# A change to a kernel

A Trainium2 kernel in Tile. Each change is traced through the code before it is run; then its result is given, and at the end why.

## The inputs

From the reference program:

~~~python
kernel_name = 'mk_adaln_d1_jaxref_r4_bd6188'
_drawn_inputs = setup_inputs
def setup_inputs(seed: int=0):
    np.random.seed(seed)
    _w = jnp.asarray
    def _L0_attn_setup():
        import jax, jax.numpy as jnp
        import numpy as np
        D_MODEL = 256
        N_HEADS = 16
        SEQ_LEN = 512
        BATCH = 4
        D_HEAD = D_MODEL // N_HEADS
        key = jax.random.key(seed)
        ks = jax.random.split(key, 5)
        s = 1.0 / np.sqrt(D_MODEL)
        x = jax.random.normal(ks[0], (BATCH, SEQ_LEN, D_MODEL), dtype=jnp.float32)
        W_qkv = jax.random.uniform(ks[1], (3 * D_MODEL, D_MODEL), jnp.float32, -s, s)
        b_qkv = jax.random.uniform(ks[2], (3 * D_MODEL,), jnp.float32, -s, s)
        W_o = jax.random.uniform(ks[3], (D_MODEL, D_MODEL), jnp.float32, -s, s)
        b_o = jax.random.uniform(ks[4], (D_MODEL,), jnp.float32, -s, s)
        return {'x': x, 'W_qkv': W_qkv, 'b_qkv': b_qkv, 'W_o': W_o, 'b_o': b_o}
    _L0_attn_in = _L0_attn_setup()
    def _L0_ffn_setup():
        import jax, jax.numpy as jnp
        import numpy as np
        D_MODEL, D_FF, N_EXPERTS, TOP_K = (256, 512, 8, 2)
        B, S = (2, 512)
        key = jax.random.key(seed)
        k1, k2, k3, k4 = jax.random.split(key, 4)
        scale = 0.02
        return {'x': jax.random.normal(k1, (B, S, D_MODEL), dtype=jnp.float32), 'gate_w': jax.random.normal(k2, (D_MODEL, N_EXPERTS), dtype=jnp.float32) * scale, 'w1': jax.random.normal(k3, (N_EXPERTS, D_MODEL, D_FF), dtype=jnp.float32) * scale, 'w2': jax.random.normal(k4, (N_EXPERTS, D_FF, D_MODEL), dtype=jnp.float32) * scale}
    _L0_ffn_in = _L0_ffn_setup()
    _L0_c = _w((lambda *s: np.random.randn(*s).astype(np.float32) * 0.05)(4, 256))
    _L0_wmod = _w((lambda *s: np.random.randn(*s).astype(np.float32) * 0.05)(256, 6 * 256) * 256 ** (-0.5))
    _d = {'L0_attn_x': _L0_attn_in['x'], 'L0_attn_W_qkv': _L0_attn_in['W_qkv'], 'L0_attn_b_qkv': _L0_attn_in['b_qkv'], 'L0_attn_W_o': _L0_attn_in['W_o'], 'L0_attn_b_o': _L0_attn_in['b_o'], 'L0_ffn_gate_w': _L0_ffn_in['gate_w'], 'L0_ffn_w1': _L0_ffn_in['w1'], 'L0_ffn_w2': _L0_ffn_in['w2'], 'L0_c': _L0_c, 'L0_wmod': _L0_wmod}
    _x0 = _d['L0_attn_x']
    _d['L0_attn_x'] = jax.random.normal(jax.random.fold_in(jax.random.key(seed), 1), (4, 1024, 256), dtype=_x0.dtype)
    del _x0
    return _d
def setup_inputs(seed=0):
    import zlib
    import numpy as np
    out = dict(_drawn_inputs(seed))
    spreads = {}
    factors = {'L0_attn_W_qkv': 7.467,
     'L0_attn_b_qkv': 8.0,
     'L0_attn_W_o': 5.903,
     'L0_attn_b_o': 21.513,
     'L0_ffn_gate_w': 4.912,
     'L0_ffn_w1': 4.274,
     'L0_ffn_w2': 4.233,
     'L0_c': 3.062,
     'L0_wmod': 3.011}
    for name, (base, spread) in spreads.items():
        noise = np.random.default_rng([zlib.crc32(name.encode()), seed]).standard_normal(out[name].shape)
        drawn = base * np.exp(spread * noise) if base else spread * noise
        out[name] = jnp.asarray(drawn.astype(out[name].dtype))
    for name, factor in factors.items():
        out[name] = (out[name] * factor).astype(out[name].dtype)
    return out
~~~

## The kernel

This version passes the check below. Parts that the changes do not touch are left out, as marked.

~~~python
from collections import deque
from contextlib import ExitStack
import concourse.bass as bass
import concourse.tile as tile
from concourse import mybir
# ... lines 6 to 15 stand in the diff
H = 16
DH = D // H
HW = 32
NQD = H * HW // P
# ... lines 20 to 25 stand in the diff
def layer_norm_stats(nc, pool, x_b, eps, tag):
    nt = x_b.shape[1]
    mv = pool.tile([P, nt, 2], F32, tag=f"mv{tag}", name=f"mv{tag}")
    for t in range(nt):
        st = pool.tile([P, 6], F32, tag=f"st{tag}", name=f"st{tag}")
        nc.vector.bn_stats(st, x_b[:, t, :])
        nc.vector.bn_aggr(mv[:, t, :], st)
    ve = pool.tile([P, nt], F32, tag=f"ve{tag}", name=f"ve{tag}")
    nc.vector.tensor_scalar(ve, mv[:, :, 1], EPS, None, ALU.add)
    rs = pool.tile([P, nt], F32, tag=f"rs{tag}", name=f"rs{tag}")
    nc.scalar.activation(rs, mv[:, :, 1], AF.Sqrt, bias=eps)
    nc.vector.reciprocal(rs, rs)
    nw = pool.tile([P, nt], F32, tag=f"nw{tag}", name=f"nw{tag}")
    nc.vector.tensor_tensor(nw, rs, rs, ALU.mult)
    nc.vector.tensor_tensor(nw, nw, ve, ALU.mult)
    nc.vector.tensor_scalar(nw, nw, -0.5, 1.5, ALU.mult, ALU.add)
    nc.vector.tensor_tensor(rs, rs, nw, ALU.mult)
    return mv, rs
def normalized(nc, pool, x_b, mv, rs, half, tag):
    xn = pool.tile([P, 4, D], F32, tag=f"xn{tag}", name=f"xn{tag}")
    for i in range(4):
        t = 4 * half + i
        nc.vector.tensor_scalar(
            xn[:, i, :], x_b[:, t, :], mv[:, t, 0:1], rs[:, t : t + 1], ALU.subtract, ALU.mult
        )
    return xn
def transposed(nc, ps, xn, dc, ident, out, scale, bias):
    for i in range(4):
        nc.tensor.transpose(ps[:, i * P : (i + 1) * P], xn[:, i, dc * P : (dc + 1) * P], ident)
    nc.scalar.activation(out, ps, AF.Identity, bias=bias, scale=scale)
@with_exitstack
def adaln_block_kernel(
    ctx: ExitStack,
    tc: tile.TileContext,
    x: bass.AP,
    wq: bass.AP,
    wk: bass.AP,
    wv: bass.AP,
    bq: bass.AP,
    bk: bass.AP,
    bv: bass.AP,
    wo: bass.AP,
# ... lines 68 to 85 stand in the diff
    for h in range(2):
        nc.sync.dma_start(out=xs[0][:, 4 * h : 4 * h + 4, :], in_=x_view[0, :, 4 * h : 4 * h + 4, :])
    ident = ctile([P, P], "ident")
    make_identity(nc, ident)
    sel = ctile([P, 4, HW], "sel")
    nc.gpsimd.memset(sel, 0.0)
    nc.gpsimd.affine_select(
        out=sel, in_=sel, compare_op=ALU.not_equal, fill=1.0, base=-DH,
        pattern=[[-HW, 4], [0, HW]], channel_multiplier=1,
    )
    cmask, kmask = ctile([P, P], "cmask"), ctile([P, P], "kmask")
    for mask, sign in ((cmask, 1), (kmask, -1)):
        nc.gpsimd.memset(mask, 0.0)
        nc.gpsimd.affine_select(
# ... lines 100 to 119 stand in the diff
    ) as sps:
        sc = sp.tile([P, NDC, B], F32, name="sc")
        nc.scalar.dma_start(out=sc, in_=cT.rearrange("(c p) b -> p c b", p=P))
        wm = sp.tile([P, NDC, 6 * D], F32, name="wm")
        nc.scalar.dma_start(out=wm, in_=wmod.rearrange("(c p) n -> p c n", p=P))
        nc.scalar.activation(sc, sc, AF.Silu)
        ps_m = sps.tile([P, 12, B], F32, name="ps_m")
        for n in range(12):
            for dc in range(NDC):
                nc.tensor.matmul(
                    ps_m[:, n, :], wm[:, dc, n * P : (n + 1) * P], sc[:, dc, :],
                    start=(dc == 0), stop=(dc == NDC - 1),
# ... lines 132 to 138 stand in the diff
            ps_g = sps.tile([P, 2, D], F32, name="ps_g")
            for i, j in enumerate((2, 5)):
                for dc in range(NDC):
                    nc.tensor.matmul(
                        ps_g[:, i, :], scb[:, dc, b, :], wm[:, dc, j * D : (j + 1) * D],
                        start=(dc == 0), stop=(dc == NDC - 1),
                    )
            g = sp2.tile([P, 2, D], F32, name="g")
            nc.scalar.copy(g, ps_g)
            sg = sp2.tile([P, 2, D], F32, name="sg")
            nc.vector.tensor_scalar(sg, g, 0.0, 2.0, ALU.is_ge, ALU.mult)
# ... lines 150 to 155 stand in the diff
        onp = pool("onp", 6)
        nrm = pool("nrm", 2)
# ... lines 158 to 164 stand in the diff
        mdp = pool("mdp", 3)
        ps_sc = pool("ps_sc", 3, space=PSUM)
        ps_av = pool("ps_av", 1, space=PSUM)
        ps_mi = pool("ps_mi", 1, space=PSUM)
        def load(ap_in, shape, name, eng=nc.sync):
            t = apool.tile(shape, F32, tag=name, name=name)
            eng.dma_start(out=t, in_=ap_in)
            return t
        wq_s = load(wq.rearrange("(c p) n -> p c n", p=P), [P, NDC, NQD * P], "wq_s")
        wk_s = load(wk.rearrange("(c p) n -> p c n", p=P), [P, NDC, NQD * P], "wk_s")
        wv_s = load(wv.rearrange("(c p) n -> p c n", p=P), [P, NDC, D], "wv_s")
        bq_s = load(bq, [P, NQD], "bq_s", nc.scalar)
        bk_s = load(bk, [P, NQD], "bk_s", nc.scalar)
        bv_s = load(bv.partition_broadcast(P), [P, D], "bv_s", nc.scalar)
        for b in range(1, B):
            nc.sync.dma_start(out=xs[b], in_=x_view[b])
        wo_s = load(wo.rearrange("(q p) n -> p q n", p=P), [P, NQD, D], "wo_s")
        nc.sync.dma_start(out=gw, in_=gate_w.rearrange("(c p) e -> p c e", p=P))
        vaug = [apool.tile([P, NT, H, HW], F32, tag=f"vaug{i}", name=f"vaug{i}") for i in range(2)]
        for v in vaug:
            nc.gpsimd.memset(v[:, :, :, DH:HW], 1.0)
        st = {}
        def misc(early=False):
            if early:
                return ps_sc.tile([P, 2, 512], F32, tag="sc", name="ps_e")[:, 0, :]
            return ps_mi.tile([P, 512], F32, tag="mi", name="ps_mi")
        def ln_pieces(b, early=False):
            def begin():
                st["ln", b] = layer_norm_stats(nc, small, xs[b], eps, "a")
                st["hT", b] = htp.tile([P, NDC, T], F32, tag="hT", name="hT")
            def piece(half, dc):
                def run():
                    if dc == 0:
                        st["xn", b] = normalized(nc, xnp, xs[b], *st["ln", b], half, "a")
                    transposed(
                        nc, misc(early), st["xn", b], dc, ident,
                        st["hT", b][:, dc, half * 512 : (half + 1) * 512],
                        scale1[:, dc, b : b + 1], modT[:, dc, b : b + 1],
                    )
                return run
            return [begin] + [piece(h, dc) for h in range(NH) for dc in range(NDC)]
        def v_pieces(b, early=False):
            def piece(t):
                def run():
                    ps = misc(early)
                    for dc in range(NDC):
                        nc.tensor.matmul(
                            ps[:, 0:D], st["hT", b][:, dc, t * P : (t + 1) * P], wv_s[:, dc, :],
                            start=(dc == 0), stop=(dc == NDC - 1),
                        )
                    nc.vector.tensor_tensor(
                        vaug[b % 2][:, t, :, 0:DH],
                        ps[:, 0:D].rearrange("p (h d) -> p h d", d=DH),
                        bv_s.rearrange("p (h d) -> p h d", d=DH),
                        ALU.add,
                    )
                return run
            return [piece(t) for t in range(NT)]
        def qk_pieces(u, early=False):
            b, qd = divmod(u, NQD)
            def piece(which, half):
                def run():
                    if (which, u) not in st:
                        st[which, u] = qkp.tile([P, T], F32, tag=which, name=which)
                    w = wq_s if which == "qT" else wk_s
                    cols = slice(half * 512, (half + 1) * 512)
                    ps = misc(early)
                    for dc in range(NDC):
                        nc.tensor.matmul(
                            ps, w[:, dc, qd * P : (qd + 1) * P], st["hT", b][:, dc, cols],
                            start=(dc == 0), stop=(dc == NDC - 1),
                        )
                    if which == "qT":
                        nc.vector.tensor_scalar(
                            st[which, u][:, cols], ps, bq_s[:, qd : qd + 1], SCALE, ALU.add, ALU.mult
                        )
                    else:
                        nc.scalar.activation(
                            st[which, u][:, cols], ps, AF.Identity, bias=bk_s[:, qd : qd + 1], scale=1.0
                        )
                return run
            return [piece(w, half) for half in range(NH) for w in ("qT", "kT")]
        m_steps = [(qt, kb) for qt in range(NT) for kb in range(qt // 4 + 1)]
        def m_step(u, i):
            qt, kb = m_steps[i]
            last = kb == qt // 4
            n = (qt % 4 + 1) * P if last else 512
            qT, kT = st["qT", u], st["kT", u]
            for pr in range(2):
                if kb == 0:
                    md = mdp.tile([P, 2, P + 2], F32, tag=f"md{pr}", name=f"md{pr}")
                    st["md", pr] = md, 0
                md, have = st["md", pr]
                ps = ps_sc.tile([P, 2, 512], F32, tag="sc", name="ps_max")
                for jj in range(2):
                    r = HW * (2 * pr + jj)
                    nc.tensor.matmul(
                        ps[:, jj, 0:n], qT[r : r + DH, qt * P : (qt + 1) * P],
                        kT[r : r + DH, kb * 512 : kb * 512 + n], start=True, stop=True,
                    )
                free = n - P if last else n
                if free:
                    nc.vector.tensor_reduce(md[:, :, P + have], ps[:, :, 0:free], AX.X, ALU.max)
                    have += 1
                    st["md", pr] = md, have
                if last:
# ... lines 271 to 278 left out
        def max_rows(u, half, early=False):
            def run():
                ps = misc(early)
                for i in range(4):
                    nc.tensor.transpose(ps[:, i * P : (i + 1) * P], negmax[half][:, i, :], ident)
                q = st["qT", u][:, half * 512 : (half + 1) * 512]
                nc.vector.tensor_tensor(q, q, ps, ALU.add)
            return run
        s_steps = [(qb, kt) for qb in range(NH) for kt in range(4 * qb + 4)]
        def s_step(u, i):
# ... lines 289 to 291 left out
            qT, kT = st["qT", u], st["kT", u]
            pts = []
            for pr in range(2):
                ps = ps_sc.tile([P, 2, 512], F32, tag="sc", name="ps_s")
                for jj in range(2):
                    r = HW * (2 * pr + jj)
                    nc.tensor.matmul(
                        ps[:, jj, 0:n], kT[r : r + DH + 1, kt * P : (kt + 1) * P],
                        qT[r : r + DH + 1, qb * 512 + r0 : (qb + 1) * 512], start=True, stop=True,
                    )
                if kt >= 4 * qb:
                    nc.vector.tensor_tensor(
                        ps[:, :, 0:P], ps[:, :, 0:P], kmask.unsqueeze(1).to_broadcast([P, 2, P]), ALU.add
                    )
                pt = pp.tile([P, 2, 512], F32, tag="pt", name="pt")
                nc.scalar.activation(pt[:, :, 0:n], ps[:, :, 0:n], AF.Exp)
                pts.append(pt)
            return u, qb, kt, r0, pts
        def av_step(u, qb, kt, r0, pts):
            b, qd = divmod(u, NQD)
            if kt == 0:
                st["av"] = ps_av.tile([P, 512], F32, tag="av", name="av")
            av = st["av"]
# ... lines 315 to 323 left out
            def run():
                if ("on", u) not in st:
                    st["on", u] = onp.tile([P, T], F32, tag="on", name="on")
                ps = misc()
                nc.tensor.matmul(ps, sel.rearrange("p j i -> p (j i)"), ot, start=True, stop=True)
                rec = nrm.tile([P, 512], F32, tag="rec", name="rec")
                nc.vector.reciprocal(rec, ps)
                nc.vector.tensor_tensor(st["on", u][:, qb * 512 : (qb + 1) * 512], ot, rec, ALU.mult)
            return run
        def gated_wo(b):
            def run():
                st["wg", b] = wgp.tile([P, NQD, D], F32, tag="wg", name="wg")
                nc.gpsimd.tensor_tensor(
                    st["wg", b], wo_s, gates[:, b, 0:1, :].to_broadcast([P, NQD, D]), ALU.mult
                )
            return run
        def wo_pieces(b):
            def piece(t):
                def run():
                    ps = misc()
                    for qd in range(NQD):
                        nc.tensor.matmul(
                            ps[:, 0:D], st["on", NQD * b + qd][:, t * P : (t + 1) * P], st["wg", b][:, qd, :],
                            start=(qd == 0), stop=(qd == NQD - 1),
                        )
                    nc.vector.tensor_tensor(xs[b][:, t, :], xs[b][:, t, :], ps[:, 0:D], ALU.add)
                return run
            return [piece(t) for t in range(NT)]
        for f in ln_pieces(0, True) + qk_pieces(0, True) + v_pieces(0, True) + qk_pieces(1, True):
            f()
        for i in range(len(m_steps)):
            m_step(0, i)
        max_rows(0, 0, True)()
        NU = B * NQD
        todo = deque([max_rows(0, 1)])
        pending = None
        def finish(av):
            run = av_step(*av)
            if run is not None:
                todo.appendleft(run)
        for u in range(NU):
            b, qd = divmod(u, NQD)
            if qd == 0 and b + 1 < B:
                todo.extend(ln_pieces(b + 1))
            if qd < 2 and b > 0:
                todo.extend(wo_pieces(b - 1)[4 * qd : 4 * qd + 4])
            if qd == 1 and b + 1 < B:
                todo.extend(v_pieces(b + 1))
            if qd == 2:
                todo.append(gated_wo(b))
            if u + 2 < NU:
                todo.extend(qk_pieces(u + 2))
            for i in range(len(s_steps)):
                now = s_step(u, i)
                if u + 1 < NU:
                    m_step(u + 1, i)
                    if m_steps[i][0] == 4 and m_steps[i][1] == 0:
                        todo.appendleft(max_rows(u + 1, 0))
                if pending is not None:
                    finish(pending)
                pending = now
                for _ in range(-(-len(todo) // (len(s_steps) - i))):
                    todo.popleft()()
            if u + 1 < NU:
                todo.appendleft(max_rows(u + 1, 1))
        finish(pending)
        todo.extend(wo_pieces(B - 1))
        while todo:
            todo.popleft()()
# ... lines 393 to 444 stand in the diff
            nc.vector.tensor_tensor(gt, other, own, ALU.is_gt)
            nc.vector.tensor_tensor(eq, other, own, ALU.is_equal)
            nc.vector.tensor_tensor(eq, eq, lower.unsqueeze(1).to_broadcast([P, NT, E, E]), ALU.mult)
            nc.vector.tensor_tensor(gt, gt, eq, ALU.add)
            rank = tmp("rank", [P, NT, E])
            nc.vector.tensor_reduce(rank, gt, AX.X, ALU.add)
            sels, tops = [], []
            for k in range(2):
                s = tmp(f"sel{k}", [P, NT, E])
                nc.vector.tensor_scalar(s, rank, float(k), None, ALU.is_equal)
                pr = tmp(f"pr{k}", [P, NT, E])
                nc.vector.tensor_tensor(pr, s, lg, ALU.mult)
                top = tmp(f"top{k}", [P, NT])
# ... lines 458 to 526 stand in the diff
    from concourse.bass_utils import run_bass_kernel_spmd
    a = {k[3:]: np.asarray(v) for k, v in inputs.items()}
    def by_head(m):
        padded = np.zeros((H, HW, m.shape[1]), m.dtype)
        padded[:, :DH] = m.reshape(H, DH, -1)
        return padded
    w_qkv, b_qkv = a["attn_W_qkv"], a["attn_b_qkv"][:, None]
    bk = by_head(b_qkv[D : 2 * D])
    bk[:, DH] = 1.0
    wo = by_head(np.ascontiguousarray(a["attn_W_o"].T))
    wo[0, DH] = a["attn_b_o"]
    laid = {
        "x": a["attn_x"],
        "wq": by_head(w_qkv[:D]).reshape(H * HW, D).T,
        "wk": by_head(w_qkv[D : 2 * D]).reshape(H * HW, D).T,
        "wv": w_qkv[2 * D :].T,
        "bq": by_head(b_qkv[:D]).reshape(NQD, P).T,
        "bk": bk.reshape(NQD, P).T,
        "bv": a["attn_b_qkv"][2 * D :],
        "wo": wo.reshape(H * HW, D),
# ... lines 547 to 554 stand in the diff
    for name, v in laid.items():
        v = np.ascontiguousarray(v)
        arrays[f"in_{name}_dram"] = v
        args.append(
            nc.dram_tensor(f"in_{name}_dram", v.shape, mybir.dt.from_np(v.dtype), kind="ExternalInput").ap()
        )
    args.append(nc.dram_tensor("out_0_dram", laid["x"].shape, F32, kind="ExternalOutput").ap())
    with tile.TileContext(nc) as tc:
        adaln_block_kernel(tc, *args)
    r = run_bass_kernel_spmd(nc, [arrays], core_ids=[0])
    return r.results[0]["out_0_dram"]
~~~

## The check

Each version is built for the chip and then run in the instruction-level simulator with its race detector on. The run must end, and the outputs must be finite and agree with the reference within bounds. A version can fail by a data race, a semaphore race, a deadlock, NaN or inf, wrong values, a read of memory that it has not written, or a refusal by the build. The simulator fills memory that was never written with NaN and refuses most reads of bytes that still belong to an earlier tile. Tile gives a tile its slot at its first write; tiles of one tag take their slots in the order in which the code first writes them, while other ready work may be reordered; a deadlock over slots is found when the kernel is built. The race detector takes semaphore waits and drains, with what follows from them, as order. Queue order serves between TensorE's matmuls and transposes, except in the row-tile case below; on another engine it does not order a compute instruction's write after an earlier compute instruction's read, whatever the distance. It also counts as data races, when nothing orders them, two engines on one PSUM bank and 32-partition quadrant, reads included; two matmuls from different row tiles of one tiling mode into one bank and quadrant; and two Pool instructions in which different Q7 cores both read or both write the same 16 partitions, the cores being counted from each operand's start partition. A wait on an engine's compute instruction covers its earlier compute instructions. Most reads of SBUF or PSUM bytes last written under another tensor's name are refused, padding included.

## Change 1, to the kernel above

~~~diff
--- before.py
+++ after.py
@@ -6,10 +6,12 @@
 from concourse.masks import make_identity
 from concourse._compat import with_exitstack
 F32 = mybir.dt.float32
+I32 = mybir.dt.int32
 AF = mybir.ActivationFunctionType
 ALU = mybir.AluOpType
 AX = mybir.AxisListType
 PSUM = bass.MemoryType.PSUM
+DRAM = bass.MemoryType.DRAM
 P = 128
 D = 256
 NDC = D // P
@@ -20,6 +22,9 @@
 E = 8
 FF = 512
 NFC = FF // P
+BLK = 256
+FW = 8
+RW = 264
 EPS = 1e-5
 MASKED = -3.0e38
 SCALE = 1.0 / DH**0.5
@@ -68,18 +73,23 @@
     cT: bass.AP,
     wmod: bass.AP,
     gate_w: bass.AP,
-    w1: bass.AP,
-    w2: bass.AP,
+    w12: bass.AP,
     out: bass.AP,
 ):
     nc = tc.nc
     B, T, _ = x.shape
     NT = T // P
     NH = T // 512
+    NTOK = B * T
+    NB = (2 * NTOK - E) // BLK + E
+    JUNK = E * NTOK
     const = ctx.enter_context(tc.tile_pool(name="const", bufs=1))
     xpool = ctx.enter_context(tc.tile_pool(name="xpool", bufs=1))
-    def ctile(shape, name):
-        return const.tile(shape, F32, tag=name, name=name)
+    dram = ctx.enter_context(tc.tile_pool(name="dram", bufs=1, space=DRAM))
+    slots = dram.tile([JUNK + BLK, RW], F32, name="slots")
+    results = dram.tile([2 * NTOK + P * FW, D], F32, name="results")
+    def ctile(shape, name, dtype=F32):
+        return const.tile(shape, dtype, tag=name, name=name)
     xs = [xpool.tile([P, NT, D], F32, tag=f"x{b}", name=f"x{b}") for b in range(B)]
     x_view = x.rearrange("b (t p) d -> b p t d", p=P)
     out_view = out.rearrange("b (t p) d -> b p t d", p=P)
@@ -100,20 +110,44 @@
             out=mask, in_=mask, compare_op=ALU.is_ge, fill=MASKED, base=0,
             pattern=[[-sign, P]], channel_multiplier=sign,
         )
-    lower = ctile([P, E, E], "lower")
-    nc.gpsimd.memset(lower, 1.0)
+    lower, upto = ctile([P, E, E], "lower"), ctile([P, E, E], "upto")
+    for mask, op in ((lower, ALU.is_gt), (upto, ALU.is_ge)):
+        nc.gpsimd.memset(mask, 1.0)
+        nc.gpsimd.affine_select(
+            out=mask, in_=mask, compare_op=op, fill=0.0, base=0,
+            pattern=[[1, E], [-1, E]], channel_multiplier=0,
+        )
+    before, ones = ctile([P, P], "before"), ctile([P, P], "ones")
+    nc.gpsimd.memset(ones, 1.0)
+    nc.gpsimd.memset(before, 1.0)
     nc.gpsimd.affine_select(
-        out=lower, in_=lower, compare_op=ALU.is_gt, fill=0.0, base=0,
-        pattern=[[1, E], [-1, E]], channel_multiplier=0,
+        out=before, in_=before, compare_op=ALU.is_gt, fill=0.0, base=0,
+        pattern=[[1, P]], channel_multiplier=-1,
     )
+    def counted(pattern, name, base=0, channel=0):
+        shape = [P, *(n for _, n in pattern)]
+        i = ctile(shape, name + "_i", I32)
+        nc.gpsimd.iota(i, pattern=pattern, base=base, channel_multiplier=channel)
+        f = ctile(shape, name)
+        nc.gpsimd.tensor_copy(f, i)
+        return i, f
+    goes = [counted([[P, B * NT]], f"goes{k}", k * NTOK, 1)[0] for k in range(2)]
+    ebase = counted([[NTOK, E]], "ebase")[1]
+    steps = counted([[BLK, NTOK // BLK]], "steps")[1]
+    blocks = counted([[1, NB]], "blocks")[1]
+    table = ctile([P, 2, NB], "table", I32)
+    cumt = ctile([P, NT + 1, E], "cumt")
+    nc.gpsimd.memset(cumt, 0.0)
     eps = ctile([P, 1], "eps")
     nc.gpsimd.memset(eps, EPS)
     negmax = [ctile([P, 4, P], f"negmax{i}") for i in range(NH)]
     for t in negmax:
         nc.gpsimd.memset(t, 0.0)
     gates = ctile([P, B, 2, D], "gates")
+    mods2 = ctile([P, B, 2, D], "mods2")
+    top_w = ctile([P, B, 2, NT], "top_w")
     modT = ctile([P, 12, B], "modT")
-    scale1 = ctile([P, 4, B], "scale1")
+    scale1 = ctile([P, 2, B], "scale1")
     gw = ctile([P, NDC, E], "gw")
     with tc.tile_pool(name="setup", bufs=1) as sp, tc.tile_pool(name="setup2", bufs=2) as sp2, tc.tile_pool(
         name="setup_ps", bufs=2, space=PSUM
@@ -132,7 +166,6 @@
                 )
         nc.vector.tensor_copy(modT, ps_m)
         nc.vector.tensor_scalar(scale1[:, 0:2, :], modT[:, 2:4, :], 1.0, None, ALU.add)
-        nc.vector.tensor_scalar(scale1[:, 2:4, :], modT[:, 8:10, :], 1.0, None, ALU.add)
         scb = sp.tile([P, NDC, B, P], F32, name="scb")
         nc.vector.tensor_copy(scb, sc.unsqueeze(3).to_broadcast([P, NDC, B, P]))
         for b in range(B):
@@ -150,6 +183,26 @@
             nc.vector.scalar_tensor_tensor(g, g, -1.0, g, ALU.mult, ALU.max)
             nc.vector.tensor_scalar(g, g, 0.25, None, ALU.max)
             nc.vector.scalar_tensor_tensor(gates[:, b, :, :], sg, -1.0, g, ALU.add, ALU.mult)
+            ps_g = sps.tile([P, 2, D], F32, name="ps_g")
+            for i, j in enumerate((4, 3)):
+                for dc in range(NDC):
+                    nc.tensor.matmul(
+                        ps_g[:, i, :], scb[:, dc, b, :], wm[:, dc, j * D : (j + 1) * D],
+                        start=(dc == 0), stop=(dc == NDC - 1),
+                    )
+            nc.vector.tensor_scalar(mods2[:, b, 0, :], ps_g[:, 0, :], 1.0, None, ALU.add)
+            nc.scalar.copy(mods2[:, b, 1, :], ps_g[:, 1, :])
+    with tc.tile_pool(name="fill", bufs=1) as fp:
+        fill = fp.tile([P, FW, RW], F32, name="fill")
+        nc.gpsimd.memset(fill, 0.0)
+        nc.gpsimd.iota(
+            fill[:, :, D].bitcast(I32), pattern=[[1, FW]], base=2 * NTOK, channel_multiplier=FW
+        )
+        for r in range(0, JUNK + BLK, P * FW):
+            n = min(P, (JUNK + BLK - r) // FW)
+            nc.scalar.dma_start(
+                out=slots[r : r + n * FW, :].rearrange("(p j) d -> p j d", j=FW), in_=fill[0:n]
+            )
     with ExitStack() as actx:
         def pool(name, bufs, **kw):
             return actx.enter_context(tc.tile_pool(name=name, bufs=bufs, **kw))
@@ -158,7 +211,7 @@
         wgp = pool("wgp", 1)
         apool = pool("apool", 1)
         small = pool("small", 3)
-        xnp = pool("xnp", 2)
+        xnp = pool("xnp", 1)
         htp = pool("htp", 2)
         qkp = pool("qkp", 3)
         pp = pool("pp", 4)
@@ -393,52 +446,72 @@
     with ExitStack() as ectx:
         def pool(name, bufs, **kw):
             return ectx.enter_context(tc.tile_pool(name=name, bufs=bufs, **kw))
-        wp = pool("wp", 1)
+        wp = pool("wp", 3)
         rp = pool("rp", 2)
-        xnp = pool("xnp2", 2)
-        htp = pool("htp2", 2)
+        hrp = pool("hrp", 2)
+        h2p = pool("h2p", 2)
+        xbp = pool("xbp", 4)
+        xtp = pool("xtp", 2)
         hp = pool("hp", 3)
-        accp = pool("accp", 2)
-        op = pool("op", 2)
-        ps_h = pool("ps_h", 3, space=PSUM)
-        ps_y = pool("ps_y", 3, space=PSUM)
-        ps_r = pool("ps_r", 2, space=PSUM)
-        w1s, w2s = [], []
-        for e in range(E):
-            w = wp.tile([P, NDC, FF], F32, tag=f"w1_{e}", name=f"w1_{e}")
-            nc.sync.dma_start(out=w, in_=w1[e].rearrange("(c p) f -> p c f", p=P))
-            w1s.append(w)
-            w = wp.tile([P, NFC, D], F32, tag=f"w2_{e}", name=f"w2_{e}")
-            nc.sync.dma_start(out=w, in_=w2[e].rearrange("(c p) d -> p c d", p=P))
-            w2s.append(w)
+        yp = pool("yp", 4)
+        op = pool("op", 3)
+        ps_x = pool("ps_x", 2, space=PSUM)
+        ps_h = pool("ps_h", 4, space=PSUM)
+        ps_y = pool("ps_y", 2, space=PSUM)
+        NJ = BLK // P
         st = {}
-        def ln2_pieces(b):
+        def misc():
+            return ps_x.tile([P, 512], F32, tag="x", name="ps_r")
+        def route_pieces(b):
             def begin():
-                st["ln"] = layer_norm_stats(nc, rp, xs[b], eps, "b")
-                st["hT", b] = htp.tile([P, NDC, T], F32, tag="h2T", name="h2T")
-            def piece(half, dc):
+                st["ln2"] = layer_norm_stats(nc, rp, xs[b], eps, "b")
+                st["hr"] = hrp.tile([P, NT, RW], F32, tag="hr", name="hr")
+                st["lg"] = rp.tile([P, NT, E], F32, tag="lg", name="lg")
+            def rows(half):
+                def run():
+                    mv, rs = st["ln2"]
+                    hr = st["hr"][:, 4 * half : 4 * half + 4, 0:D]
+                    for i in range(4):
+                        t = 4 * half + i
+                        nc.vector.tensor_scalar(
+                            hr[:, i, :], xs[b][:, t, :], mv[:, t, 0:1], rs[:, t : t + 1], ALU.subtract, ALU.mult
+                        )
+                    for i, op in enumerate((ALU.mult, ALU.add)):
+                        nc.gpsimd.tensor_tensor(hr, hr, mods2[:, b, i : i + 1, :].to_broadcast([P, 4, D]), op)
+                return run
+            def turned(half, dc):
                 def run():
                     if dc == 0:
-                        st["xn"] = normalized(nc, xnp, xs[b], *st["ln"], half, "b")
-                    transposed(
-                        nc, ps_r.tile([P, 512], F32, tag="r", name="ps_t"), st["xn"], dc, ident,
-                        st["hT", b][:, dc, half * 512 : (half + 1) * 512],
-                        scale1[:, 2 + dc, b : b + 1], modT[:, 6 + dc, b : b + 1],
-                    )
+                        st["h2T"] = h2p.tile([P, NDC, 512], F32, tag="h2T", name="h2T")
+                    ps = misc()
+                    for i in range(4):
+                        nc.tensor.transpose(
+                            ps[:, i * P : (i + 1) * P], st["hr"][:, 4 * half + i, dc * P : (dc + 1) * P], ident
+                        )
+                    nc.scalar.copy(st["h2T"][:, dc, :], ps)
                 return run
-            return [begin] + [piece(h, dc) for h in range(NH) for dc in range(NDC)] + [lambda: route(b)]
-        def route(b):
-            ps = ps_r.tile([P, NT, E], F32, tag="r", name="ps_l")
-            for t in range(NT):
-                for dc in range(NDC):
-                    nc.tensor.matmul(
-                        ps[:, t, :], st["hT", b][:, dc, t * P : (t + 1) * P], gw[:, dc, :],
-                        start=(dc == 0), stop=(dc == NDC - 1),
-                    )
-            def tmp(name, shape):
-                return rp.tile(shape, F32, tag=name, name=name)
-            lg = tmp("lg", [P, NT, E])
-            nc.vector.tensor_copy(lg, ps)
+            def logits(half):
+                def run():
+                    ps = misc()
+                    for i in range(4):
+                        for dc in range(NDC):
+                            nc.tensor.matmul(
+                                ps[:, i * E : (i + 1) * E], st["h2T"][:, dc, i * P : (i + 1) * P], gw[:, dc, :],
+                                start=(dc == 0), stop=(dc == NDC - 1),
+                            )
+                    nc.vector.tensor_copy(
+                        st["lg"][:, 4 * half : 4 * half + 4, :],
+                        ps[:, 0 : 4 * E].rearrange("p (i e) -> p i e", e=E),
+                    )
+                return run
+            out = [begin]
+            for h in range(NH):
+                out += [rows(h), turned(h, 0), turned(h, 1), logits(h)]
+            return out + [lambda: choose(b), lambda: place(b)] + [lambda k=k: send(b, k) for k in range(2)]
+        def tmp(name, shape, dtype=F32):
+            return rp.tile(shape, dtype, tag=name, name=name)
+        def choose(b):
+            lg = st["lg"]
             other = lg.unsqueeze(2).to_broadcast([P, NT, E, E])
             own = lg.unsqueeze(3).to_broadcast([P, NT, E, E])
             gt, eq = tmp("gt", [P, NT, E, E]), tmp("eq", [P, NT, E, E])
@@ -458,69 +531,161 @@
                 nc.vector.tensor_reduce(top, pr, AX.X, ALU.add)
                 sels.append(s)
                 tops.append(top)
+            st["sels"] = sels
             ex = tmp("ex", [P, NT])
             nc.vector.tensor_tensor(ex, tops[1], tops[0], ALU.subtract)
             nc.scalar.activation(ex, ex, AF.Exp)
-            wa, wb = tmp("wa", [P, NT]), tmp("wb", [P, NT])
+            wa = tmp("wa", [P, NT])
             nc.vector.tensor_scalar(wa, ex, 1.0, None, ALU.add)
-            nc.vector.reciprocal(wa, wa)
-            nc.vector.tensor_tensor(wb, wa, ex, ALU.mult)
-            for s, w in zip(sels, (wa, wb)):
-                nc.vector.tensor_tensor(s, s, w.unsqueeze(2).to_broadcast([P, NT, E]), ALU.mult)
-            comb = tmp("comb", [P, NT, E])
-            nc.vector.tensor_tensor(comb, sels[0], sels[1], ALU.add)
-            st["comb", b] = comb
-        def hidden(b, e, half):
-            hs = hp.tile([P, NFC, 512], F32, tag="hs", name="hs")
-            for fc in range(NFC):
-                ps = ps_h.tile([P, 512], F32, tag="h", name="ps_h")
-                for dc in range(NDC):
-                    nc.tensor.matmul(
-                        ps, w1s[e][:, dc, fc * P : (fc + 1) * P],
-                        st["hT", b][:, dc, half * 512 : (half + 1) * 512],
-                        start=(dc == 0), stop=(dc == NDC - 1),
-                    )
-                nc.scalar.activation(hs[:, fc, :], ps, AF.Silu)
-            return b, e, half, hs
-        def combine(b, e, half, hs):
-            if (e, half) == (0, 0):
-                st["acc", b] = accp.tile([P, NT, D], F32, tag="acc", name="acc")
-            acc, comb = st["acc", b], st["comb", b]
-            if e == E - 1:
-                o = op.tile([P, 4, D], F32, tag="o", name="o")
-            for i in range(4):
-                t = 4 * half + i
-                ps = ps_y.tile([P, D], F32, tag="y", name="ps_y")
+            nc.vector.reciprocal(top_w[:, b, 0, :], wa)
+            nc.vector.tensor_tensor(top_w[:, b, 1, :], top_w[:, b, 0, :], ex, ALU.mult)
+        def place(b):
+            sels = st["sels"]
+            both = tmp("both", [P, NT, E])
+            nc.vector.tensor_tensor(both, sels[0], sels[1], ALU.add)
+            if b > 0:
+                nc.vector.tensor_copy(cumt[:, 0, :], cumt[:, NT, :])
+            for t in range(NT):
+                nc.vector.tensor_tensor(cumt[:, t + 1, :], cumt[:, t, :], both[:, t, :], ALU.add)
+            ps = misc()[:, 0 : NT * E]
+            nc.tensor.matmul(ps, before, both.rearrange("p t e -> p (t e)"), start=True, stop=False)
+            nc.tensor.matmul(ps, ones, cumt[:, 0:NT, :].rearrange("p t e -> p (t e)"), start=False, stop=True)
+            at = tmp("at", [P, NT, E])
+            nc.vector.tensor_tensor(
+                at, ps.rearrange("p (t e) -> p t e", e=E), ebase.unsqueeze(1).to_broadcast([P, NT, E]), ALU.add
+            )
+            slot = tmp("slot", [P, 2, NT])
+            for k in range(2):
+                nc.vector.tensor_tensor(sels[k], sels[k], at, ALU.mult)
+                nc.vector.tensor_reduce(slot[:, k, :], sels[k], AX.X, ALU.add)
+            st["slot"] = tmp("sloti", [P, 2, NT], I32)
+            nc.vector.tensor_copy(st["slot"], slot)
+        def send(b, k):
+            hr = st["hr"]
+            nc.vector.tensor_copy(hr[:, :, D].bitcast(I32), goes[k][:, b * NT : (b + 1) * NT])
+            nc.vector.tensor_copy(hr[:, :, D + 1], top_w[:, b, k, :])
+            for t in range(NT):
+                sent = nc.gpsimd.indirect_dma_start(
+                    out=slots, out_offset=bass.IndirectOffsetOnAxis(ap=st["slot"][:, k, t : t + 1], axis=0),
+                    in_=hr[:, t, :], in_offset=None,
+                ).ins
+                tc.declare_no_dep(sent, group="sent", reason="no two tokens have the same slot")
+                tc.add_to_no_dep_group("sent", sent)
+        for b in range(B):
+            for f in route_pieces(b):
+                f()
+        ps = misc()[:, 0:E]
+        nc.tensor.matmul(ps, ones, cumt[:, NT, :], start=True, stop=True)
+        count = tmp("count", [P, E])
+        nc.vector.tensor_copy(count, ps)
+        n_steps = NTOK // BLK
+        more = tmp("more", [P, E, n_steps])
+        nc.vector.tensor_tensor(
+            more, count.unsqueeze(2).to_broadcast([P, E, n_steps]),
+            steps.unsqueeze(1).to_broadcast([P, E, n_steps]), ALU.is_gt,
+        )
+        nb = tmp("nb", [P, E])
+        nc.vector.tensor_reduce(nb, more, AX.X, ALU.add)
+        ends = tmp("ends", [P, E, E])
+        nc.vector.tensor_tensor(ends, nb.unsqueeze(1).to_broadcast([P, E, E]), upto, ALU.mult)
+        end = tmp("end", [P, E])
+        nc.vector.tensor_reduce(end, ends, AX.X, ALU.add)
+        past = tmp("past", [P, NB, E])
+        nc.vector.tensor_tensor(
+            past, blocks.unsqueeze(2).to_broadcast([P, NB, E]),
+            end.unsqueeze(1).to_broadcast([P, NB, E]), ALU.is_ge,
+        )
+        expert, first = tmp("expert", [P, NB]), tmp("first", [P, NB])
+        nc.vector.tensor_reduce(expert, past, AX.X, ALU.add)
+        nc.vector.tensor_tensor(past, past, nb.unsqueeze(1).to_broadcast([P, NB, E]), ALU.mult)
+        nc.vector.tensor_reduce(first, past, AX.X, ALU.add)
+        nc.vector.tensor_tensor(first, blocks, first, ALU.subtract)
+        nc.vector.tensor_scalar(first, first, float(BLK), None, ALU.mult)
+        live = tmp("live", [P, NB])
+        nc.vector.tensor_scalar(live, expert, float(E), None, ALU.is_lt)
+        nc.vector.tensor_tensor(first, first, live, ALU.mult)
+        nc.vector.scalar_tensor_tensor(first, expert, float(NTOK), first, ALU.mult, ALU.add)
+        nc.vector.tensor_scalar(expert, expert, float(E - 1), None, ALU.min)
+        nc.vector.tensor_copy(table[:, 0, :], expert)
+        nc.vector.tensor_copy(table[:, 1, :], first)
+        def fetch(i):
+            e, r = (
+                nc.values_load(
+                    table[0:1, k, i : i + 1], engines=[mybir.EngineType.SP], min_val=0, max_val=m,
+                    skip_runtime_bounds_check_because="the table is made on the chip",
+                )
+                for k, m in ((0, E - 1), (1, JUNK))
+            )
+            xb = xbp.tile([P, NJ, RW], F32, tag="xb", name="xb")
+            nc.sync.dma_start(out=xb, in_=slots[bass.ds(r, BLK), :].rearrange("(p j) d -> p j d", j=NJ))
+            w = wp.tile([P, NDC * FF + NFC * D], F32, tag="w", name="w")
+            nc.sync.dma_start(out=w, in_=w12[bass.ds(e, 1)].rearrange("a p n -> (a p) n"))
+            return xb, w[:, 0 : NDC * FF].rearrange("p (c f) -> p c f", c=NDC), w[:, NDC * FF :].rearrange(
+                "p (c d) -> p c d", c=NFC
+            )
+        def turned(xb):
+            ps = ps_x.tile([P, NDC, BLK], F32, tag="x", name="ps_x")
+            for dc in range(NDC):
+                for j in range(NJ):
+                    nc.tensor.transpose(ps[:, dc, j * P : (j + 1) * P], xb[:, j, dc * P : (dc + 1) * P], ident)
+            xt = xtp.tile([P, NDC, BLK], F32, tag="xt", name="xt")
+            nc.vector.tensor_copy(xt, ps)
+            return xt
+        def hidden(xt, w):
+            hs = hp.tile([P, NFC, BLK], F32, tag="hs", name="hs")
+            for f2 in range(NFC // 2):
+                ps = ps_h.tile([P, 2, BLK], F32, tag="h", name="ps_h")
+                for k in range(2):
+                    fc = 2 * f2 + k
+                    for dc in range(NDC):
+                        nc.tensor.matmul(
+                            ps[:, k, :], w[:, dc, fc * P : (fc + 1) * P], xt[:, dc, :],
+                            start=(dc == 0), stop=(dc == NDC - 1),
+                        )
+                nc.scalar.activation(hs[:, 2 * f2 : 2 * f2 + 2, :], ps, AF.Silu)
+            return hs
+        def answered(xb, hs, w):
+            ps = ps_y.tile([P, NJ, D], F32, tag="y", name="ps_y")
+            for j in range(NJ):
                 for fc in range(NFC):
                     nc.tensor.matmul(
-                        ps, hs[:, fc, i * P : (i + 1) * P], w2s[e][:, fc, :],
+                        ps[:, j, :], hs[:, fc, j * P : (j + 1) * P], w[:, fc, :],
                         start=(fc == 0), stop=(fc == NFC - 1),
                     )
-                if e == 0:
-                    nc.vector.tensor_scalar(acc[:, t, :], ps, comb[:, t, 0:1], None, ALU.mult)
-                else:
-                    nc.vector.scalar_tensor_tensor(
-                        acc[:, t, :], ps, comb[:, t, e : e + 1], acc[:, t, :], ALU.mult, ALU.add
-                    )
-                if e == E - 1:
-                    nc.gpsimd.tensor_tensor(o[:, i, :], acc[:, t, :], gates[:, b, 1, :], ALU.mult)
-                    nc.gpsimd.tensor_tensor(o[:, i, :], o[:, i, :], xs[b][:, t, :], ALU.add)
-            if e == E - 1:
-                nc.sync.dma_start(out=out_view[b, :, 4 * half : 4 * half + 4, :], in_=o)
-        for f in ln2_pieces(0):
-            f()
-        pending = None
+            y = yp.tile([P, NJ, D], F32, tag="y", name="y")
+            for j in range(NJ):
+                nc.vector.tensor_scalar(y[:, j, :], ps[:, j, :], xb[:, j, D + 1 : D + 2], None, ALU.mult)
+                back = nc.gpsimd.indirect_dma_start(
+                    out=results, out_offset=bass.IndirectOffsetOnAxis(ap=xb[:, j, D : D + 1].bitcast(I32), axis=0),
+                    in_=y[:, j, :], in_offset=None,
+                ).ins
+                tc.declare_no_dep(back, group="back", reason="no two slots have the same place")
+                tc.add_to_no_dep_group("back", back)
+        ready, last = None, None
+        for i in range(NB + 2):
+            if i < NB:
+                xb, wa, wb = fetch(i)
+                new = turned(xb), xb, wa, wb
+            if 1 <= i <= NB:
+                xt, xb1, wa1, wb1 = ready
+                hs = hidden(xt, wa1)
+            if last is not None:
+                answered(*last)
+            last = (xb1, hs, wb1) if 1 <= i <= NB else None
+            ready = new
         for b in range(B):
-            todo = deque(ln2_pieces(b + 1) if b + 1 < B else [])
-            for e in range(E):
-                for half in range(NH):
-                    now = hidden(b, e, half)
-                    if pending is not None:
-                        combine(*pending)
-                    pending = now
-                    if todo and e >= 1:
-                        todo.popleft()()
-        combine(*pending)
+            for half in range(2):
+                at = slice(4 * half, 4 * half + 4)
+                y = op.tile([P, 2, 4, D], F32, tag="yy", name="yy")
+                for k in range(2):
+                    r = k * NTOK + b * T + half * 512
+                    nc.sync.dma_start(
+                        out=y[:, k], in_=results[r : r + 512, :].rearrange("(t p) d -> p t d", p=P)
+                    )
+                nc.vector.tensor_tensor(y[:, 0], y[:, 0], y[:, 1], ALU.add)
+                nc.vector.tensor_tensor(y[:, 0], y[:, 0], gates[:, b, 1:2, :].to_broadcast([P, 4, D]), ALU.mult)
+                nc.gpsimd.tensor_tensor(y[:, 0], y[:, 0], xs[b][:, at, :], ALU.add)
+                nc.scalar.dma_start(out=out_view[b, :, at, :], in_=y[:, 0])
 def kernel(**inputs):
     import numpy as np
     import concourse.bacc as bacc
@@ -547,8 +712,13 @@
         "cT": a["c"].T,
         "wmod": a["wmod"],
         "gate_w": a["ffn_gate_w"],
-        "w1": a["ffn_w1"],
-        "w2": a["ffn_w2"],
+        "w12": np.concatenate(
+            [
+                m.reshape(E, -1, P, m.shape[2]).transpose(0, 2, 1, 3).reshape(E, P, -1)
+                for m in (a["ffn_w1"], a["ffn_w2"])
+            ],
+            axis=2,
+        ),
     }
     nc = bacc.Bacc("TRN2", target_bir_lowering=False, num_devices=1)
     arrays, args = {}, []
~~~

### Trace

1. Hunks in order.
- Constants: `I32`, `DRAM`, `BLK = 256`, `FW = 8`, `RW = 264`; `w1`, `w2` become `w12`.
- `NTOK = 4096`, `NB = (8192-8)//256+8 = 39`, `JUNK = 32768`; DRAM tiles `slots` [33024, 264], `results` [9216, 256].
- New GpSimd constants `upto`, `before`, `ones`, `goes`, `ebase`, `steps`, `blocks`, `cumt`; tiles `table`, `mods2`, `top_w`; `scale1` shrinks to [P, 2, B].
- The `scale1[:, 2:4]` line is removed.
- Setup loop: a second `ps_g` [P, 2, 256] f32, read into `mods2`.
- Pool `fill`: memset, iota, 33 DMAs into `slots`.
- `xnp` 2 → 1.
- Expert stage rewritten: pools `ps_x` 2, `ps_h` 4, `ps_y` 2; routing, scatter, `table`, `fetch`, expert blocks, final gather.
- Host: `w12` is [8, 128, 2048].

2. The second `ps_g`. It holds 2 × 256 × 4 = 2048 bytes per partition, exactly one bank. It shares the tag `ps_g`, so the two tiles of a trip alternate over 2 slots; with `ps_m` the pool takes 4 banks. Matmul groups: i = 0 closes at `dc = 1` before i = 1 starts, so the second `start` clears bits but leaves the finished data. Columns j = 4 and j = 3 match the old `modT[:, 8:10]` scale and `modT[:, 6+dc]` shift. The readers are `nc.vector.tensor_scalar(mods2[:, b, 0, :], ps_g[:, 0, :], ...)` on VectorE and `nc.scalar.copy(mods2[:, b, 1, :], ps_g[:, 1, :])` on ScalarE: same bank, all four quadrants, disjoint columns. Can they overlap, or can the VectorE read overlap the i = 1 matmuls? The Trainium skill, "PSUM — Partial Sum Buffer", states that such pairs collide, reads included. Tile tracks dependencies per bank and serializes any same-bank pair of two engines within one tensor, and both accesses are to one tile. Ordered.

3. SBUF in the attention stage. New constants: `mods2` 8192 bytes, `before` and `ones` 1024, `goes` 4 × 128, `table` 312, `cumt` 288, `top_w` 256, `upto` 256, small ones about 500: roughly 11.3 KiB. `xnp` gives back 4 KiB. The `fill` pool (8448 bytes) closes first. Sizes of some attention tiles lie in omitted lines, so the total cannot be formed. With one `xn` slot, half 1 `dc == 0` is written after both transposes of half 0 in code order, so the slot frees without a cycle.

4. Expert-stage space. PSUM 2 + 4 + 2 = 8 banks, each tile 2048 bytes; tag "x" is shared by `ps_r` and `ps_x`. SBUF in KiB: `wp` 24, `hrp` 16.5, `h2p` 8, `xbp` 8.25, `xtp` 4, `hp` 12, `yp` 8, `op` 24, `rp` about 20, `xs` 32, constants about 27: about 184 of 208.

5. The fill. `r = 0`: n = 128; last `r = 32768`: n = min(128, 256//8) = 32, rows to 33024. Every row is written. Column 256 holds 8192 + 8p + j, at most 9215, inside `results`; weight 0. In a block starting at row r (a multiple of 256), the rows are 256 consecutive residues mod 1024, so junk indices in one scatter are unique.

6. What `send` reads. `hr` is [P, 8, 264]. Writers: `rows` writes `hr[:, 4*half:4*half+4, 0:D]`, columns 0–255; `send` writes `hr[:, :, D]` (256) and `hr[:, :, D + 1]` (257). `turned` only reads. Who writes columns 258–263? `begin` only calls `hrp.tile(...)`; there is no memset of `hr`. All of `begin`, `rows`, `turned` and `send` stand in the diff, and omitted lines 271–323 precede the name. The scatter reads `in_=hr[:, t, :]`, all 264 columns. At b = 0, k = 0, t = 0 it reads 24 bytes per partition never written under the name `hr`. The expert pools open after the setup, fill and attention pools close, so these bytes most likely were last written under an attention tile's name. The check refuses such a read, padding included. If the bytes were untouched, they are still an unwritten read, although no compute uses columns 258–263 of `xb`. This read happens on every schedule.

7. Earlier steps of routing, since they run before step 6. `rows`: GpSimd multiplies then adds `hr` by `mods2` broadcasts, all operands starting at partition 0, so each core keeps its 16 partitions. `logits`: 4 groups of 8 columns in one bank, each closed before the next start; `ps[:, 0:32]` is fully written. `place`: `before[p, m] = 1` for m > p counts earlier partitions; `cumt[:, 0]` is zero from the memset at b = 0 and copied from `cumt[:, 8]` later; both matmuls fill columns 0–63. The slot is `e*4096 + count`, below 32768 and exact in fp32. `goes[k]` = k·4096 + p + 128·(8b + t), matching the final gather's rows. `iota` into a strided `bitcast(I32)` view steps 264 elements, within the step field. None of these fails.

8. Races in `send`. For k = 1 the copies overwrite `hr[:, :, 256:258]` after the k = 0 scatters read them; Tile draws that write-after-read edge from the tile history. Group "sent" drops only scatter-to-scatter edges, and slots differ per token and k. The Trainium skill does not say how the detector sizes an indirect write.

9. Group "back". Live blocks may carry junk rows with equal residues, and dead blocks all fetch rows 32768–33023, whose indices are 8192–8447. With about 1024 tokens per expert, live blocks number around 36, leaving about 3 dead ones that write the same `results` rows with no edge between them. That is a real write-write overlap, possibly a data race, but it lies after every `send`.

10. Block pipeline. Trip i: `fetch(i)`, `hidden(i-1)`, `answered(i-2)`. `w` is live for three blocks with 3 slots; `w(i)` takes the slot of i−3, released in trip i−1. `xb` has 4 slots. `first` for block 0 is 0; dead blocks give `8*4096 = JUNK`, ending at row 33024. `values_load` takes 78 values on SP; the Trainium skill does not say whether registers suffice.

11. Weighing. The unwritten columns 258–263 of `hr` are read by the first scatter on every schedule. The junk-row overlap in "back" is later and depends on the detector. A build refusal for space or registers does not follow from the printed lines. The forecast is a refused read of bytes not written under `hr` at the first `indirect_dma_start` in `send`.

Verdict before the run: it reads memory that it has not written, or goes out of bounds (chance of passing: 17 in 100).

### Result

The version read memory that it had not written, or went out of bounds.

~~~text
RuntimeError: Attempt to read data for sbuf tensor hr_6988 (id: 888) accessed memory that's potentially conflicting with
  - wk_s_340 (line 223, id: 52)
~~~

## Trying a fix

Step 6 found this fault. `hr_6988` is the tile that `send` scatters whole; `wk_s_340` is the attention weight whose bytes still lie under its unwritten columns 258 to 263. A repair can write those columns in every `hr`, and `begin` creates each one.

~~~diff
--- before.py
+++ after.py
@@ -467,4 +467,5 @@
                 st["ln2"] = layer_norm_stats(nc, rp, xs[b], eps, "b")
                 st["hr"] = hrp.tile([P, NT, RW], F32, tag="hr", name="hr")
+                nc.gpsimd.memset(st["hr"][:, :, D + 2 : RW], 0.0)
                 st["lg"] = rp.tile([P, NT, E], F32, tag="lg", name="lg")
             def rows(half):
~~~

`rows`, `send` and the memset now write columns 0 to 255, 256 to 257 and 258 to 263, so every scatter reads written bytes. No space is added, and the memset, as the first write, waits for the slot's earlier scatters. The main risk is the fault that the refusal hid: dead blocks write the same junk rows of `results` inside group "back" with no order between them. That keeps the chance near even. Chance of passing: 56 in 100.

The patched version failed with a data race.

~~~text
RaceCondition: Single-core race (core 0)
WRITE(results_64) without proper synchronization with prior op WRITE(results_64) that updates DMASW6_49 to 272, but this WRITE only waited on DMASW6_49 >= 256. Both are SDMA packets (numbered per (queue, engine) ring, over the whole run, in the order their producers registered them): prior is packet #134 on SWDGE queue 0 (qPoolDynamic) engine 5; current is packet #136 on SWDGE queue 0 (qPoolDynamic) engine 5: same ring (engine 5), but no packet from #134 up to (not including) #136 carries DMB or WB, and a bit on the later packet itself orders nothing before it. Remedy: DMB or WB on the earlier [cut]
[cut]
~~~

### A second try, on top of the first

The first fault is gone; a race that it hid now shows. Two SDMA packets, #134 and #136 of engine 5, write `results_64`. The later one waited for `DMASW6_49` >= 256, where the earlier one raises it to 272. `answered` issues two scatters a block, so the two are likely the same j of neighbouring blocks. Every dead block fetches the 256 rows from `JUNK`, so its scatters name rows 8192 to 8447 again; live padding repeats rows too, since the fill's `iota` restarts every 1024 rows. The line that set it off is `tc.declare_no_dep(back, ...)`, whose reason, "no two slots have the same place", is false. A repair must order these scatters. Dropping that declaration does so for dead and live padding alike; distinct rows would need a larger `results` and separate dead blocks. Group "sent" is sound, as its slots differ.

~~~diff
--- before.py
+++ after.py
@@ -657,10 +657,8 @@
             for j in range(NJ):
                 nc.vector.tensor_scalar(y[:, j, :], ps[:, j, :], xb[:, j, D + 1 : D + 2], None, ALU.mult)
-                back = nc.gpsimd.indirect_dma_start(
+                nc.gpsimd.indirect_dma_start(
                     out=results, out_offset=bass.IndirectOffsetOnAxis(ap=xb[:, j, D : D + 1].bitcast(I32), axis=0),
                     in_=y[:, j, :], in_offset=None,
-                ).ins
-                tc.declare_no_dep(back, group="back", reason="no two slots have the same place")
-                tc.add_to_no_dep_group("back", back)
+                )
         ready, last = None, None
         for i in range(NB + 2):
~~~

Tile now makes each scatter into `results` wait for the one before, so repeated junk rows are written in order; within one scatter the rows are distinct. The waits follow code order, so no cycle over `y` or `xb` slots arises, and no space is added. What remains is a fault still hidden in the final gather or in the values. The routing arithmetic holds when recounted, so a pass is likely. Chance of passing: 85 in 100.

The patched version passed the check.

The runs confirm both causes: the memset ended the refusal and ordering the scatters ended the race; the patched version was not run on a chip. The printed message does not name the rows; that they are junk rows follows from the code, since the rows in `goes` are all distinct. The patch cures both faults for the check but adds more order than needed: scatters to different rows no longer overlap. "A repair must order these scatters" is too strong, as junk rows distinct across all blocks would also serve: they need a fill `iota` that does not restart, a larger `results`, and a separate part of a larger `slots` for each dead block, chosen where `first` is computed.

## Why change 1 failed

The check's rule decides the first fault: most reads of SBUF or PSUM bytes last written under another tensor's name are refused, padding included. The second rests on the rings: in this Pool ring, where by the message no packet from the earlier one on carries DMB or WB, a write after an earlier write is unordered without a wait or an explicit drain. Before the change there was neither `hr` nor `results`. By the code, a chip would not be harmed by the read: the expert blocks use only columns 0–257 of `xb`. Nor would the unordered writes harm the result: they meet only in rows from 8192 on, and the final gather reads rows 0–8191 of `results`.

On a chip. Only the checker objects to this; by the code and the pages no harm to the result on a chip follows (not run).

The trace in hindsight. Step 6 decided the first fault: it listed the writers of `hr` and followed the unwritten columns to `in_=hr[:, t, :]`. The first result settles the doubts of steps 3, 4, 6 and 10: the build accepted the space and the 78 `values_load` values, and the old owner is an attention tile. Steps 3 and 4 rested on left-out lines and estimated sizes, and the sizes that step 3 lists add up to about 11.1 KiB, not 11.3; step 9 guessed about 36 live blocks. Step 9 also named the second fault, the overlap in group "back". The first run stopped before it, the run of the first try reported it as a data race, and the patched version passed once those scatters were ordered.

To carry over. Where a new tile has a padded row width and a DMA moves whole rows, list the writers column by column: a column left over is read without having been written, and where its bytes still belong to an earlier tile the read is refused. Where a declaration drops the order between scatters, check its reason for padding rows and dead blocks too.
